# A change to a kernel

A Trainium2 kernel in raw Bass. Each change is traced through the code before it is run; then its result is given, and at the end why.

## The inputs

From the reference program:

~~~python
kernel_name = 'mk_early_fusion_embed_d1_tok_img256_r4_2f1540'
~~~

The reference program's inputs, by name, type and shape:

~~~text
x: float32 [16, 64, 56, 56]
x_txt: int32 [16, 77]
pos_S: int32 [77]
L0_tok_W1: float32 [576, 64]
L0_tok_b1: float32 [64]
L0_tok_W2: float32 [64, 576]
L0_tok_b2: float32 [576]
L0_tok_W3: float32 [576, 64]
L0_tok_b3: float32 [64]
L0_txt_emb_table: float32 [16, 64]
L0_txt_input_weight: float32 [1]
L0_txt_position_weight: float32 [1]
L0_txt_ln1_w: float32 [6, 64]
L0_txt_ln1_b: float32 [6, 64]
L0_txt_ln2_w: float32 [6, 64]
L0_txt_ln2_b: float32 [6, 64]
L0_txt_w1: float32 [6, 64, 256]
L0_txt_b1: float32 [6, 256]
L0_txt_w2: float32 [6, 256, 64]
L0_txt_b2: float32 [6, 64]
L0_txt_lnf_w: float32 [64]
L0_txt_lnf_b: float32 [64]
L0_attn_t: float32 [4]
L0_attn_w_qkv: float32 [64, 384]
L0_attn_mem_kv: float32 [2, 4, 32, 4]
L0_attn_w_out: float32 [128, 64]
L0_attn_b_out: float32 [64]
L0_attn_g_out: float32 [64]
L0_attn_g_pre: float32 [64]
L0_ffn_gate_w: float32 [64, 8]
L0_ffn_gate_b: float32 [8]
L0_ffn_w1: float32 [8, 64, 256]
L0_ffn_b1: float32 [8, 256]
L0_ffn_w2: float32 [8, 256, 64]
L0_ffn_b2: float32 [8, 64]
~~~

## The kernel

This version passes the check below. Parts that the changes do not touch are left out, as marked.

~~~python
from contextlib import ExitStack
import concourse.bass as bass
from concourse import mybir
F32 = mybir.dt.float32
I32 = mybir.dt.int32
ALU = mybir.AluOpType
ACT = mybir.ActivationFunctionType
AX = mybir.AxisListType.X
P = 128
C = 64
NB = 16
HW = 56
# ... lines 13 to 15 left out
N = IMG + SEQ
TOK = NB * N
# ... lines 18 to 26 left out
HALFS = HEADS // 2 * SEQ
FF = 256
# ... lines 29 to 32 left out
CP = N // CH
AH, AD, MEM = 4, 32, 4
HID = AH * AD
NP = -(-CH // 2)
KW = 4 * CP
E = 8
CAP = -(-(5 * TOK) // (4 * E))
ST = 504
SP_ = 126
# ... lines 42 to 47 stand in the diff
FMAX = 3.4028234663852886e38
CX = C + E + 1
QW = HID + E
YP = 7
assert CH * CP == N and NP <= 16
assert CLEARS * P * 357 == SLOTS * RW
def early_fusion(nc, x_pad, x_txt, pos_ids, tw1, tb1, tw2, tb2, tw3, tb3, emb, iw, pw, ln1w, ln1b, ln2w, ln2b,
                 fw1, fb1, fw2, fb2, wqkv, memk, memv, wout, bout, gout, gpre, gate, gateb_d, ew1, eb1, ew2, eb2,
# ... lines 56 to 61 stand in the diff
    slots_f = slots_d.rearrange("t c -> (t c)")
    with ExitStack() as ctx:
        def sb(name, shape, dt=F32):
            return ctx.enter_context(nc.sbuf_tensor(name, shape, dt))
        def sem(name):
            return ctx.enter_context(nc.semaphore(name))
        PS = ctx.enter_context(nc.psum_tensor("PS", [P, 8, 512], F32))
        ident = sb("ident", [P, P])
        spare = sb("spare", [P, 16])
        spare2 = sb("spare2", [1, 48])
        halfneg = sb("halfneg", [P, 2 * CH])
# ... lines 73 to 79 stand in the diff
        ONER = sb("ONER", [P, CP])
        memk_s = sb("memk_s", [P, MEM])
        NKR = [sb(f"NKR{i}", [P, HID]) for i in range(2)]
        VM = sb("VM", [MEM, HID + 1])
        V = [sb(f"V{i}", [CP, 4, HID + 1]) for i in range(2)]
        BD = sb("BD", [P, P])
        wout_s = sb("wout_s", [P, CX])
        bout_s = sb("bout_s", [P, CX])
        gout_s = sb("gout_s", [CP, CX])
# ... lines 89 to 129 left out
        tw1s = sb("tw1s", [P, FF])
# ... lines 131 to 142 left out
        toki = sb("toki", [16, NB * SEQ], I32)
        tokf = sb("tokf", [16, NB * SEQ])
        vocab = sb("vocab", [P, 8])
        posi = sb("posi", [P, SEQ], I32)
# ... lines 147 to 162 left out
        ROW = [sb(f"ROW{i}", [CP, CH, RW]) for i in range(2)]
# ... lines 164 to 192 left out
        FX = [sb(f"FX{i}", [CP, CH]) for i in range(2)]
        LG = sb("LG", [CP, CH, E])
        D = sb("D", [CP, CH, E])
        EX = sb("EX", [CP, CH, E])
        CAND = sb("CAND", [CP, CH, E])
        OH = sb("OH", [CP, E, CH])
        SC = sb("SC", [CP, E, CH])
        PX = sb("PX", [CP, E, CH])
# ... lines 201 to 222 stand in the diff
            ptr_done pt_done pv_done ao_done aod softd ffw x2_tr x2_cp f1_mm gelu_done f2_mm f2_add
            emb_oh emb_mm embd wts xb_done passed_pe passed_dve passed_pool
            x_in0 x_in1 f_xc f_sq f_var f_pow f_xs f_xn f_xr fd f_tr f_trc f_km f_kmx f_nk f_nkr f_wrow f_em f_emt f_emc f_fx f_fy g_mm g_cp wqd q_g p_lx
# ... lines 226 to 239 stand in the diff
                  (bias_t[:], bias_d), (hmask[0:C, :], hmask_d[:, 0:HEADS // 2]), (hmask[C:P, :], hmask_d[:, HEADS // 2:HEADS]), (vocab[:], vocab_d), (toki[:], x_txt), (posi[:], pos_ids),
                  (tabs[:], table_d), (embs[:], emb), (iws[:, 0:1], iw), (iws[:, 1:2], pw), (gpre_s[:], gpre),
                  (WQ[:], wqkv), (memk_s[:], memk), (VM[:], memv), (wout_s[:, 0:C], wout), (bout_s[0:CP, 0:C], bout), (bout_s[CP:P, 0:C], bout[0:P - CP, :]),
                  (gateb[:], gateb_d), (centre[:], centre_d), (boutT_s[:, 0:CP], boutT), (boutT_s[:, CP:P], boutT[:, 0:P - CP]), (goutc_s[:], goutc),
                  (gout_s[:, 0:C], gout), (gate_s[:], gate), (BD[:], bd_d), (TRI[:], tri_d), (KEEP[:], keep_d), (DESC[:], desc_d),
                  (TKN[:], tokn_d), (lnw[:, 2, :], ln1w[0]), (lnw[:, 3, :], ln1b[0])]
        ALL_CONSTS = 16 * len(consts)
        UPPER = -4096
        def parts(ap):
            return ap.bitcast(mybir.dt.float32r)
        class Chain:
            def __init__(self, eng, s, base):
                self.eng, self.s, self.base, self.n = eng, s, base, 0
            def after(self, ins, own=False):
                self.n += 1
                ins.then_inc(self.s, 1)
                self.eng.wait_ge(self.s, self.base + self.n)
                if own:
                    self.eng.sem_inc(z["passed_dve"], 1)
# ... lines 259 to 262 left out
        def half_layers(eng, step):
# ... lines 264 to 286 left out
        def first(G, n):
            return isinstance(G, int) and G < n
# ... lines 289 to 292 left out
        def all_batches(eng, batch, halves=False):
            def kw(h):
                return dict(h=h) if halves else {}
            batch(-1, 1, grp=False, post1=False, post2=False, **kw(-1))
            batch(0, 0, post1=False, post2=False, **kw(0))
            batch(1, 1, post2=False, **kw(0))
            for k in range(NB // 2 - 2):
                for par in range(2):
                    batch(2 * k + 2 + par, par, **kw(k + 1))
            batch(NB - 2, 0, **kw(NB // 2 - 1))
            batch(NB - 1, 1, pre=False, **kw(NB // 2 - 1))
# ... lines 304 to 324 stand in the diff
        def _(sp):
            for dst, src in consts:
                sp.dma_start(dst, src).then_inc(z["consts"], 16)
            def load_tile(par, b, g):
                for half in range(2):
                    rows = slice(C * half, C * half + C)
                    sp.dma_start(PA[par][rows, :], x_pad[b, :, bass.ds(g * (ROWS * PW) + half, 10 * PW)]
                                 ).then_inc(pa_in[par], 16)
                    sp.dma_start(PB[par][rows, :], x_pad[b, :, bass.ds(g * (ROWS * PW) + 2 + half * PW, 8 * PW)]
                                 ).then_inc(pa_in[par], 16)
            def store_tile(i, par, b, g):
                sp.wait_ge(z["mix_out"], i + 1)
                sp.dma_start(h_f[bass.ds(b * (N * C) + g * (TT * C), TT * C)].rearrange("(a p f) -> p a f", a=2, p=TP),
# ... lines 338 to 343 stand in the diff
                             zeros[:, :]).then_inc(z["wts"], 16)
            for l in range(LAYERS):
                for n in range(PER_LAYER):
                    i = l * PER_LAYER + n
                    if n == HALF_STEPS - 1:
                        sp.wait_ge(z["ln_out"], 4 * l + 1)
                        for half in range(2):
                            sp.dma_start(tw1s[C * half:C * half + C, :], fw1[l]).then_inc(z["ffw"], 16)
# ... lines 352 to 376 left out
            def load_x(b, par):
                sp.dma_start(X[par][:, :, :].rearrange("p j c -> p (j c)"),
                             h_f[bass.ds(b * (N * C), N * C)].rearrange("(p f) -> p f", p=CP)).then_inc(x_in[par], 16)
            def store_h(b, par):
                sp.wait_ge(z["p_h2"], b + 1)
                sp.dma_start(out_f[bass.ds(b * (N * C), N * C)].rearrange("(p j c) -> p j c", p=CP, j=CH),
# ... lines 383 to 385 left out
            sp.wait_ge(z["f_xr"], 1)
            load_x(2, 0)
            for k in range(NB // 2 - 2):
                for d in range(1, 3):
                    sp.wait_ge(z["f_xr"], 2 * k + d + 1)
                    load_x(2 * k + d + 2, d % 2)
                    store_h(2 * k + d - 1, 1 - d % 2)
            sp.wait_ge(z["f_xr"], NB - 2)
# ... lines 394 to 433 stand in the diff
            def wait_first(s, value):
                pe.wait_ge(s, value)
                if not isinstance(value, int):
                    pe.sem_inc(z["passed_pe"], 1)
            def mm(o, w, r, start=True, stop=True):
                return nc.tensor.matmul(o, w, r, start=start, stop=stop)
            def views(par, half, c):
                pa = PA[par][:, :].rearrange("p (r w) -> p r w", w=PW)
                pb = PB[par][:, :].rearrange("p (r w) -> p r w", w=PW)
                r0 = 4 * half
# ... lines 444 to 448 left out
            def conv(i, par, rounds):
                pe.wait_ge(pa_in[par], 64 * rounds)
                for c in range(NCH):
                    for half in range(2):
                        last = mm(PS[C * half:C * half + C, 0, 0:HALF], w1c[:, c, :], views(par, half, c),
# ... lines 454 to 457 left out
            def gates(i, c0=0, c1=NCH):
                for c in range(c0, c1):
                    if c >= 4:
                        wait_first(z["tanh_done"], NCH * i + c - 2)
                    bank, o = gate_place(c)
                    for half in range(2):
                        rows = slice(C * half, C * half + C)
                        last = mm(PS[:, bank + half, o:o + HALF], w2c[rows, c, :], H1[rows, :])
                    last.then_inc(z["gate_mm"], 1)
            def mix(i):
                for c in range(NCH):
                    wait_first(z["prod_done"], NCH * i + c + 1)
                    for half in range(2):
                        last = mm(PS[C * half:C * half + C, 5, 0:HALF], w3c[:, c, :],
                                  TS[:, c, HALF * half:HALF * half + HALF], start=(c == 0), stop=(c == NCH - 1))
                last.then_inc(z["mix_mm"], 1)
            def turn_out(i):
                wait_first(z["mt_done"], i + 1)
                for r in range(2):
                    last = nc.tensor.transpose(PS[0:TP, 5, 256 + P * r:256 + P * r + P], MT[:, r::2], ident[:, :])
                last.then_inc(z["mt_tr"], 1)
            def text_turn(j, q):
                wait_first(z["v9_done"], j + 1)
                nc.tensor.transpose(PS[:, 0, 256:256 + SEQ], XB[q][:, :, :].rearrange("p a c -> p (a c)"),
                                    ident[0:SEQ, 0:SEQ]
                                    ).then_inc(z["t_done"], 1)
            def text_scores(j):
                pe.wait_ge(z["kx_done"], j + 1)
                pe.wait_ge(z["ao_done"], j + 1)
                for s in range(2):
                    rows = slice(C * s, C * s + C)
                    last = mm(PS[0:SEQ, 6 + s, 0:HALFS], XT[rows, :], KX[rows, :, :])
                last.then_inc(z["sc_done"], 1)
            def text_probs_turn(j):
                pe.wait_ge(z["exp_done"], j + 1)
                for h in range(HEADS):
                    s, o = h // 4, h % 4 * SEQ
                    last = nc.tensor.transpose(PS[0:SEQ, 6 + s, o:o + SEQ], PR[:, s, o:o + SEQ], ident[0:SEQ, 0:SEQ])
                last.then_inc(z["ptr_done"], 1)
            def text_values(j, q):
                pe.wait_ge(z["pt_done"], j + 1)
                for h in range(HEADS):
                    s, o = h // 4, h % 4 * SEQ
                    last = mm(PS[0:SEQ, 6, 384 + 9 * h:393 + 9 * h], PT[:, s, o:o + SEQ], V9[q][:, h, :])
# ... lines 502 to 504 left out
            for c in range(8):
                last = mm(PS[0:SEQ, 0, 0:C], poh[:, c, :], tabs[:, c, :], start=(c == 0), stop=(c == 7))
            for b in range(NB):
                last = mm(PS[0:SEQ, 1 + b // 8, C * (b % 8):C * (b % 8) + C], tokf[:, SEQ * b:SEQ * b + SEQ], embs[:, :])
            last.then_inc(z["emb_mm"], 1)
            pe.wait_ge(z["embd"], 4)
            def ffn_turn(k, g):
                wait_first(z["ln_out"], k * 2 + 2)
                for m in range(4):
                    last = nc.tensor.transpose(PS[:, 7, SEQ * m:SEQ * m + SEQ],
                                               XNt[:, GB * g + 2 * m:GB * g + 2 * m + 2, :].rearrange("p a c -> p (a c)"),
                                               ident[0:SEQ, 0:SEQ])
                last.then_inc(z["x2_tr"], 1)
            def ffn_up(k, f):
                for a in range(2):
                    rows = slice(C * a, C * a + C)
                    last = mm(PS[:, 6 + a, 0:HALFS], tw1s[rows, P * f:P * f + P], X2T[rows, :])
                last.then_inc(z["f1_mm"], 1)
            def ffn_down(k):
                pe.wait_ge(z["gelu_done"], k * 2 + 2)
                for n in range(GB):
                    for f in range(2):
                        last = mm(PS[0:SEQ, 6, C * n:C * n + C], GH[:, f, n % 2, SEQ * (n // 2):SEQ * (n // 2) + SEQ],
# ... lines 528 to 595 left out
            mm(PS[:, TA, 0:E], centre[:, :], gate_s[:, :])
            nc.tensor.transpose(PS[0:C, TB, 0:P], wout_s[:, 0:C], ident[:, :]).then_inc(z["g_mm"], 1)
            pe.wait_ge(z["g_cp"], 1)
            mm(PS[:, TA, 0:E + 1], WOT[:, :], GO[:, :])
            mm(PS[:, TB, 0:E + 1], boutT_s[:, :], GO[:, :]).then_inc(z["g_mm"], 1)
            pe.wait_ge(z["g_cp"], 2)
            def turn_x(n):
                for p in range(4 * n, min(4 * n + 4, NP)):
                    o = CP * (p - 4 * n)
                    last = nc.tensor.transpose(PS[:, T2, o:o + CP], XN[:, 2 * p:2 * p + 2, :].rearrange("p a c -> p (a c)"),
                                               ident[0:CP, 0:CP])
                last.then_inc(z["f_tr"], 1)
            def part_of(G, u, par, js, steps):
                for n, kinds in steps:
                    if n:
                        pe.wait_ge(z["q_st"], 4 * G + 2 * n)
                    for j in js:
                        half, kind = j % 2, kinds[j % 2]
                        p, rows, o = j // 2, slice(C * half, C * half + C), HID * (j % 4)
                        x = XNT[par][rows, CP * p:CP * p + CP]
                        if kind == "q":
                            last = mm(PS[0:CP, u, o:o + HID], x, WQ[rows, 0:HID])
                        elif kind == "k":
                            last = mm(PS[0:CP, 2, o:o + HID], x, WQ[rows, QW:QW + HID], start=False,
                                      stop=(n == 2 and j >= js[-1] - 1))
                        else:
                            last = mm(PS[0:CP, 3, o:o + HID], x, WQ[rows, QW + HID:QW + 2 * HID])
# ... lines 623 to 631 left out
            def key_shift(par, n):
                mm(PS[0:CP, 2, 0:HID * n].rearrange("p (n c) -> p n c", n=n), parts(ONER[:, :]),
                   parts(NKR[par][:, :]).unsqueeze(1).to_broadcast([P, n, HID]), stop=False)
# ... lines 635 to 644 left out
            def project_keys(b, par):
                G = NG * b
                key_shift(par, 4)
                for half in range(2):
                    if half:
                        pe.wait_ge(z["q_kh"], b + 1)
                    rows = slice(C * half, C * half + C)
                    for j in (half, 2 + half):
                        last = mm(PS[0:CP, 2, HID * j:HID * j + HID], XNT[par][rows, CP * (j // 2):CP * (j // 2) + CP],
                                  WQ[rows, QW:QW + HID], start=False, stop=(j == 3))
                    last.then_inc(z["q_mm"] if half else z["q_kh"], 1)
            def context(b, par, g):
# ... lines 657 to 660 left out
                for j in chunks(g):
                    last = mm(PS[:, CTX, 0:HID + 1], EK[u][:, j % 4, :], V[u][:, j % 4, :],
                              start=False, stop=(j == CH - 1))
                last.then_inc(z["q_ctx"], 1)
            def gate_x(par, g):
                for p in range(4 * g - 12, min(4 * g - 8, NP)):
                    mm(PS[0:CP, CTX, XO + 2 * E * p:XO + 2 * E * p + 2 * E], XNT[par][:, CP * p:CP * p + CP],
                       G2[:, :, :].rearrange("p a e -> p (a e)"), start=False, stop=False)
            def turn_q(b, par, g):
# ... lines 670 to 674 left out
                for j in chunks(g):
                    o = CP * (j % 4)
                    last = nc.tensor.transpose(PS[:, T2, o:o + CP], QN[u][:, j % 4, :], ident[0:CP, 0:CP])
                last.then_inc(z["q_tr"], 1)
            def keys(b, par, n):
# ... lines 680 to 684 left out
                for half, bank in ((0, TB), (1, TA)):
                    rows = slice(C * half, C * half + C)
                    last = mm(PS[:, bank, 0:w], WQ[rows, QW:QW + HID], XNT[par][rows, o:o + w])
                last.then_inc(z["f_km"], 1)
            def outputs(b, par, r):
# ... lines 690 to 694 left out
                for j in round_of(r):
                    last = mm(PS[0:CP, TA, CX * (j % YP):CX * (j % YP) + CX], QT[1 - par][:, CP * j:CP * j + CP], MM[:, :])
                last.then_inc(z["p_y"], 1)
            def batch(b, par, grp=True, pre=True, post1=True, post2=True):
                for g in range(NG):
                    if post1 and g == 0:
                        wait_first(z["p_cn"], b)
                        nc.tensor.transpose(PS[:, TA, 0:P], CN[:, :], ident[:, :]).then_inc(z["p_ct"], 1)
                    if grp and g + 1 < NG:
                        project(b, par, g + 1)
                    if post1 and g == 0:
                        pe.wait_ge(z["p_ctc"], b)
                        mm(PS[:, TA, 0:CX], CT[:, :], wout_s[:, :]).then_inc(z["p_m"], 1)
                    if post2 and g == 3:
                        pe.wait_ge(z["p_rt"], b - 1)
                        mm(PS[0:CP, TB, 0:E], TRI[:, :], RT[:, :], start=True, stop=False)
                        mm(PS[0:CP, TB, 0:E], ONES[0:CP, :], CR[:, :], start=False, stop=True).then_inc(z["p_tri"], 1)
# ... lines 712 to 726 left out
                    if grp and g == 0:
                        pe.wait_ge(z["f_emc"], b + 1)
                        mm(PS[:, CTX, 0:HID + 1], EMT[par][:, :], VM[:, :], start=True, stop=False)
# ... lines 730 to 737 left out
                    if pre and g == 6:
                        pe.wait_ge(z["f_nk"], b + 2)
                        mm(PS[0:2, TA, 0:P], NKP[:, :], ident[:, :]).then_inc(z["f_nkr"], 1)
                    if post1 and 1 <= g < 3:
                        outputs(b, par, 2 * g - 1)
                    if pre and 4 <= g < 6:
                        keys(b + 1, 1 - par, 2 * g - 7)
                    if pre and g == 6:
                        pe.wait_ge(z["f_wrow"], b + 2)
                        project_keys(b + 1, 1 - par)
# ... lines 748 to 785 stand in the diff
        def _(act):
            def fn(o, i, f, **kw):
                return nc.scalar.activation(o, i, f, **kw)
            def relu(i):
                act.wait_ge(z["conv_done"], i + 1)
                fn(H1[:, :], PS[:, 0, 0:HALF], ACT.Relu, bias=b1c[:, 0:1]).then_inc(z["relu_done"], 1)
            def tanhs(i, c0=0, c1=NCH):
                for c in range(c0, c1):
                    act.wait_ge(z["gate_mm"], NCH * i + min(c // 2 * 2 + 2, NCH))
                    m = C if c == NCH - 1 else P
                    bank, o = gate_place(c)
                    fn(S[0:m, c, :].rearrange("p (a f) -> p a f", a=2), PS[0:m, bank:bank + 2, o:o + HALF], ACT.Tanh,
                       bias=b2c[0:m, c:c + 1], scale=0.5).then_inc(z["tanh_done"], 1)
            def add_bias(i):
                act.wait_ge(z["mix_mm"], i + 1)
                fn(MT[:, :], PS[:, 5, 0:HALF], ACT.Identity, bias=b3c[:, 0:1]).then_inc(z["mt_done"], 1)
            def square_ln(n, b0=0, b1=NB):
                act.wait_ge(z["ln_xc"], n + 1)
                fn(TSQ[:, b0:b1, :], TC_[:, b0:b1, :], ACT.Square).then_inc(z["ln_sq"], 1)
            def next_hidden(i):
                relu(i + 1)
            def gelu(k, f):
                act.wait_ge(z["f1_mm"], k * 2 + f + 1)
                fn(GH[:, f, :, :], PS[:, 6:8, 0:HALFS], ACT.Gelu, bias=tb1s[:, f:f + 1]).then_inc(z["gelu_done"], 1)
            def chain_tanhs(i, k):
                tanhs(i, 0, 2)
                act.wait_ge(z["x2_tr"], k + 1)
                fn(X2T[:, :], PS[:, 7, 0:HALFS], ACT.Copy).then_inc(z["x2_cp"], 1)
# ... lines 814 to 819 left out
            def step(l, d, g, chain=True):
                k = l * 2 + d - 1
                b0 = GB * (1 - g)
                for t in range(HALF_STEPS):
# ... lines 824 to 833 left out
                    else:
                        j = text_at(l, d, tt)
                        act.wait_ge(z["t_done"], j + 1)
                        fn(XT[:, :], PS[:, 0, 256:256 + SEQ], ACT.Copy).then_inc(z["xt_done"], 1)
# ... lines 838 to 844 left out
                        fn(PR[:, :, :], SB_[:, :, :], ACT.Exp).then_inc(z["exp_done"], 1)
                        act.wait_ge(z["ptr_done"], j + 1)
                        fn(PT[:, :, :], PS[0:SEQ, 6:8, 0:HALFS], ACT.Copy).then_inc(z["pt_done"], 1)
# ... lines 848 to 862 left out
            def copy_x(b, par, n):
# ... lines 864 to 866 left out
                fn(XNT[par][:, o:o + w], PS[:, T2, 0:w], ACT.Copy).then_inc(z["f_trc"], 1)
            def copy_q(b, par, g):
                act.wait_ge(z["q_tr"], NG * b + g + 1)
                w = CP * len(chunks(g))
                fn(QT[par][:, 4 * CP * g:4 * CP * g + w], PS[:, T2, 0:w], ACT.Copy).then_inc(z["q_trc"], 1)
            def take_y(b, r):
# ... lines 873 to 875 left out
                fn(Y[:, YP * r:YP * r + n, :], y, ACT.Copy)
                fn(SQ2[:, YP * r:YP * r + n, :], y[:, :, 0:C], ACT.Square).then_inc(z["p_yb"], 1)
            def square_h2(par, j0, j1):
                for j in range(j0, j1):
                    last = fn(SQ3[:, j, :], ROW[par][:, j, 0:C], ACT.Square, bias=ms[:, j:j + 1], accum_out=vv3[:, j:j + 1])
                if j1 == CH:
                    last.then_inc(z["p_v2s"], 1)
            def residual(b, par, j0, j1):
                for j in range(j0, j1):
                    last = fn(XR[par][:, j, :], X[par][:, j, :], ACT.Identity, bias=XS_[par][:, 1, j:j + 1],
# ... lines 886 to 888 left out
            def take_kv(b, par, g):
# ... lines 890 to 895 left out
                fn(V[u][:, 0:n, 0:HID], PS[0:CP, 3, 0:HID * n].rearrange("p (n c) -> p n c", n=n), ACT.Copy
                   ).then_inc(z["q_v"], 1)
                fn(EK[u][:, 0:n, :], PS[0:CP, 2, 0:HID * n].rearrange("p (n c) -> p n c", n=n), ACT.Exp
                   ).then_inc(z["q_ek"], 1)
            def batch(b, par, grp=True, pre=True, post1=True, post2=True):
                for g in range(NG):
                    if grp and g == 0:
                        take_kv(b, par, 0)
                        act.wait_ge(z["f_emt"], b + 1)
                        fn(EMT[par][:, :], PS[0:MEM, TB, 0:P], ACT.Copy).then_inc(z["f_emc"], 1)
# ... lines 906 to 911 left out
                    if pre and g == 1:
                        act.wait_ge(z["f_xc"], b + 2)
                        fn(SQ[:, :, :], XC[:, :, :], ACT.Square).then_inc(z["f_sq"], 1)
                    if post2 and g == 3:
                        act.wait_ge(z["p_d"], b - 1)
                        fn(EX[:, :, :], D[:, :, :], ACT.Exp).then_inc(z["p_ex"], 1)
# ... lines 918 to 932 left out
                    if grp:
# ... lines 934 to 937 left out
                        fn(QE[u][:, 0:n, :], QS[u][:, 0:n, :], ACT.Exp).then_inc(z["q_exp"], 1)
                    if pre and g == 6:
                        act.wait_ge(z["f_nk"], b + 2)
                        fn(EM[:, :], memk_s[:, :], ACT.Exp, bias=NK[1 - par][:, :]).then_inc(z["f_em"], 1)
                    if post2 and g == 0:
                        square_h2(par, 20, CH)
                    if post1 and g == 6:
                        square_h2(1 - par, 7, 13)
            all_batches(act, batch)
# ... lines 947 to 974 stand in the diff
        def _(pool):
            gp = nc.gpsimd
            for n, s in enumerate(scat + e_sc):
                pool.dma_start(spare2[0:1, 8 * n:8 * n + 8], vocab_d[0:1, :]).then_inc(s, 16)
            pool.wait_ge(z["zeroed"], 1)
            def ln_power(n, b0=0, b1=NB):
                pool.wait_ge(z["ln_var"], n + 1)
                gp.tensor_tensor(strs[:, b0:b1], st2[:, b0:b1], halfneg[0:SEQ, b0:b1], ALU.pow).then_inc(z["ln_pow"], 1)
            ln_power(0)
            def step(l, d, g, chain=True):
# ... lines 985 to 987 left out
                for tt in range(GB):
# ... lines 989 to 992 left out
                    gp.tensor_copy(XB[q][:, :, :], XNt[:, b:b + 1, :].to_broadcast([SEQ, 2, C]))
                    gp.tensor_copy(V9[q][:, :, 0:HD], XNt[:, b, :].rearrange("p (h d) -> p h d", h=HEADS)
# ... lines 995 to 1000 left out
            def scatter(b, par, js):
                for j in js:
                    gp.indirect_dma_start(out=slots_d[:, :],
                                          out_offset=bass.IndirectOffsetOnAxis(ap=SLOT[par][:, j:j + 1], axis=0),
                                          in_=ROW[par][:, j, :], in_offset=None, bounds_check=SLOTS - 1,
                                          oob_is_err=False).then_inc(scat[par], 16)
            def batch(b, par, grp=True, pre=True, post1=True, post2=True):
                if post1:
                    pool.wait_ge(z["p_ss"], b)
                    gp.tensor_tensor(rr2[:, :], vv2[:, :], halfneg[0:CP, 0:CH], ALU.pow).then_inc(z["p_pow"], 1)
                if post2:
                    pool.wait_ge(z["p_slot"], b - 1)
                    scatter(b - 2, par, range(0, MOST))
                if post1:
                    pool.wait_ge(z["p_v3"], b)
                    gp.tensor_tensor(rr3[:, :], vv3[:, :], halfneg[0:CP, 0:CH], ALU.pow).then_inc(z["p_pw3"], 1)
                if post2:
                    scatter(b - 2, par, range(MOST, CH))
            MOST = 17
# ... lines 1020 to 1034 stand in the diff
            def bc(ap, shape):
                return ap.to_broadcast(shape)
            LNX = [SEQ, NB, C]
            def ln_centre(n, b0, b1):
                ch = Chain(dve, z["lnd"], n * LN_STEPS)
                ch.after(ve.reduce_sum(st1[:, b0:b1], XS[:, b0:b1, :], AX))
                ch.after(ve.tensor_scalar(st1[:, b0:b1], st1[:, b0:b1], -1.0 / C, None, ALU.mult))
                ve.tensor_tensor(TC_[:, b0:b1, :], XS[:, b0:b1, :], bc(st1[:, b0:b1].unsqueeze(2), [SEQ, b1 - b0, C]),
                                 ALU.add).then_inc(z["ln_xc"], 1)
# ... lines 1044 to 1080 left out
            def attend_out(j, b):
# ... lines 1082 to 1087 left out
                xs = XS[:, bass.ds(b, 1), :].rearrange("p o c -> p (o c)")
                ve.tensor_tensor(xs, xs, AO[:, :, :].rearrange("p h d -> p (h d)"), ALU.add).then_inc(z["ao_done"], 1)
            def softmax(j):
# ... lines 1091 to 1095 left out
                ve.tensor_tensor(s3, s3, bc(mx[:, :].unsqueeze(2), [SEQ, HEADS, SEQ]), ALU.subtract
# ... lines 1097 to 1109 left out
            for n, (s, v) in enumerate(credits):
# ... lines 1111 to 1121 left out
            ve.tensor_copy(parts(ONER[:, :]), ONES[:, :])
            for par in range(2):
                ve.tensor_copy(parts(NKR[par][:, :]), zeros[:, 0:HID])
# ... lines 1125 to 1220 left out
            for half in range(2):
                ve.tensor_copy(G2[C * half:C * half + C, half, :], PS[C * half:C * half + C, TA, 0:E])
# ... lines 1223 to 1232 left out
            def queries(b, par, g, grp, post1):
# ... lines 1234 to 1246 left out
                if grp:
                    dve.wait_ge(z["q_gd"], count if before else 1)
                    ve.tensor_tensor(heads(QS[u], n), q4, bc(qm[:, 0:n, :].unsqueeze(3), [CP, n, AH, AD]),
                                     ALU.subtract).then_inc(z["q_sub"], 1)
# ... lines 1251 to 1262 left out
            def batch(b, par, grp=True, pre=True, post1=True, post2=True, h=0):
# ... lines 1264 to 1268 left out
                for g in range(NG):
# ... lines 1270 to 1280 left out
                    if pre and g == 6:
# ... lines 1282 to 1285 left out
                        cp.after(ve.tensor_scalar(NKP[:, 0:1].bitcast(I32), NK[1 - par][:, :].bitcast(I32), UPPER, None,
                                                  ALU.bitwise_and))
                        ve.tensor_tensor(NKP[:, 1:2], NK[1 - par][:, :], NKP[:, 0:1], ALU.subtract
                                         ).then_inc(z["f_nk"], 1)
                    if pre and g == 2:
                        if not (isinstance(b, int) and b < 0):
# ... lines 1292 to 1320 left out
                    if pre and g == 1:
# ... lines 1322 to 1326 left out
                        cp.after(ve.tensor_scalar(rr[:, :].bitcast(I32), vv[:, :].bitcast(I32), 1, None,
                                                  ALU.logical_shift_right))
                        cp.after(ve.tensor_scalar(rr[:, :].bitcast(I32), rr[:, :].bitcast(I32), -1.0, MAGIC, ALU.mult,
# ... lines 1330 to 1340 left out
                    if post2 and g == 2:
# ... lines 1342 to 1352 left out
                        ve.tensor_tensor(D[:, :, :], lg, bc(gs[:, 3, :].unsqueeze(2), [CP, CH, E]), ALU.subtract
# ... lines 1354 to 1395 left out
                    if post1 and g == 5:
# ... lines 1397 to 1405 left out
                        dve.wait_ge(z["q_g"], b)
                        ve.tensor_tensor(LG[:, :, :], XG[1 - par][:, :, :], Y[:, :, C:C + E], ALU.add)
                        ve.tensor_tensor(ms[:, :], fsp[:, :], Y[:, :, C + E], ALU.subtract).then_inc(z["p_ms"], 1)
                        dve.wait_ge(z["p_ms"], b)
                    if pre and g == 6:
                        dve.wait_ge(z["f_nkr"], b + 2)
                        ve.tensor_copy(parts(NKR[1 - par][0:2, 0:P]), PS[0:2, TA, 0:P]).then_inc(z["f_wrow"], 1)
                        assert cp.n == PRE, cp.n
# ... lines 1414 to 1436 stand in the diff
                ch = Chain(dve, z["ed"], (t - 2) * EXP)
                dve.wait_ge(e_in[r], rounds_of(t - 2, r))
                ve.tensor_scalar(t0[:, :], R[r][:, :, C + 3], 0.0, float(FAR), ALU.is_equal, ALU.mult)
                ch.after(ve.tensor_scalar(t1[:, :], R[r][:, :, C + 3], -1.0, None, ALU.add))
                dve.wait_ge(e_sc[r], 16 * (t - 2 - r) + 16)
                ve.tensor_tensor(IDX[r][:, :], t0[:, :], t1[:, :], ALU.add)
                dve.wait_ge(z["e_y"], t - 1)
                ve.tensor_tensor(YE[:, :, :], PS[0:SP_, 7, 0:4 * C].rearrange("p (j c) -> p j c", c=C),
                                 bc(R[r][:, :, C + 2:C + 3], XS4), ALU.mult).then_inc(z["e_yb"], 1)
                dve.wait_ge(z["e_yb"], t - 1)
                ch.after(ve.tensor_scalar(GE_[:, :, :], YE[:, :, :], -FMAX, None, ALU.is_ge))
                ve.tensor_tensor(EQ[:, :, :], YE[:, :, :], YE[:, :, :], ALU.is_equal)
                ch.after(ve.tensor_scalar(CE[:, :, :], YE[:, :, :], 1e4, -1e4, ALU.min, ALU.max))
                ch.after(ve.scalar_tensor_tensor(FM[:, :, :], YE[:, :, :], FMAX, GE_[:, :, :],
                                                 op0=ALU.is_le, op1=ALU.mult))
                ch.after(ve.tensor_tensor(CE[:, :, :], CE[:, :, :], EQ[:, :, :], ALU.mult), own=True)
                ch.after(ve.copy_predicated(CE[:, :, :], FM[:, :, :].bitcast(I32), YE[:, :, :]))
                ve.tensor_tensor(OE[r][:, :, :], CE[:, :, :], R[r][:, :, 0:C], ALU.add).then_inc(z["e_o"], 1)
                assert ch.n == EXP, ch.n
            all_tiles(dve, slot)
def kernel(**inputs):
# ... lines 1458 to 1467 left out
    def rows_of(w):
        w = w.reshape(C, 9, -1)
        o = np.zeros((P, NCH, w.shape[2]), f32)
        for c, taps in enumerate(pairs):
            for s, t in enumerate(taps):
# ... lines 1473 to 1477 left out
    for c, taps in enumerate(pairs):
        for s, t in enumerate(taps):
# ... lines 1480 to 1498 left out
    bias = (right + left).astype(f32).transpose(1, 0, 2).reshape(SEQ, 2, HALFS)
# ... lines 1500 to 1508 left out
    ins = dict(
# ... lines 1510 to 1519 left out
        goutc=g["L0_attn_g_out"][:, None], centre_d=np.tile(np.eye(C) - 1.0 / C, 2).astype(f32), ew1=np.concatenate([g["L0_ffn_w1"]] * 2, 1), eb1=g["L0_ffn_b1"].reshape(E, 2, P).transpose(0, 2, 1),
        ew2=g["L0_ffn_w2"].reshape(E, 2, P, C).transpose(0, 2, 1, 3), eb2=g["L0_ffn_b2"][:, :, None],
        ident_d=np.eye(P, dtype=f32), table_d=table, bias_d=bias, hmask_d=hmask, bd_d=bd, tri_d=tri,
# ... lines 1523 to 1525 left out
    for name, a in ins.items():
        a = np.ascontiguousarray(a)
        arrays["in_" + name] = a
        args[name] = nc.dram_tensor("in_" + name, a.shape, mybir.dt.from_np(a.dtype), kind="ExternalInput").ap()
    out = nc.dram_tensor("out_0", (NB, N, C), F32, kind="ExternalOutput").ap()
# ... lines 1531 to 1533 left out
~~~

## The check

Each version is built for the chip and then run in the instruction-level simulator with its race detector on. The run must end, and the outputs must be finite and agree with the reference within bounds. A version can fail by a data race, a semaphore race, a deadlock, NaN or inf, wrong values, a read of memory that it has not written, or a refusal by the build. The simulator fills memory that was never written with NaN and refuses most reads of bytes that still belong to an earlier tile.

## Change 1, to the kernel above

~~~diff
--- before.py
+++ after.py
@@ -42,6 +42,9 @@
 TILES_E = -(-CAP // ST)
 STRIDE = TILES_E * ST
 SLOTS = E * STRIDE
+PAIR = 2 * SP_
+LIVE = E * TILES_E
+WPK = FF + 2 * C + 3
 RW = C + 4
 CLEARS = LAYERS * NB
 FAR = 1 << 20
@@ -56,6 +59,7 @@
                  centre_d, boutT, goutc, ident_d, table_d, bias_d, hmask_d, bd_d, tri_d, keep_d, desc_d, vocab_d, tokn_d, out):
     h_d = nc.dram_tensor("h_scratch", (TOK, C), F32, kind="Internal").ap()
     slots_d = nc.dram_tensor("slots_scratch", (SLOTS, RW), F32, kind="Internal").ap()
+    experts_d = nc.dram_tensor("experts_scratch", (E, P, WPK), F32, kind="Internal").ap()
     h_f = h_d.rearrange("t c -> (t c)")
     out_f = out.rearrange("b n c -> (b n c)")
     out_rows = out.rearrange("b n c -> (b n) c")
@@ -73,7 +77,6 @@
         zeros = sb("zeros", [P, 357])
         XNT = [sb(f"XNT{i}", [P, NP * CP]) for i in range(2)]
         WQ = sb("WQ", [P, QW + 2 * HID])
-        WU = sb("WU", [P, FF])
         G2 = sb("G2", [P, 2, E])
         gpre_s = sb("gpre_s", [P, 1])
         KM = sb("KM", [P, 5])
@@ -201,22 +204,17 @@
         RT = sb("RT", [CP, E])
         SLOT = [sb(f"SLOT{i}", [CP, CH], I32) for i in range(2)]
         R = [sb(f"R{i}", [SP_, 4, RW]) for i in range(4)]
-        RX = [sb(f"RX{i}", [SP_, 4, 2, C]) for i in range(2)]
-        XE = [sb(f"XE{i}", [P, ST]) for i in range(2)]
-        HE = [sb(f"HE{i}", [P, 2, ST]) for i in range(2)]
+        RX = [sb(f"RX{i}", [SP_, 4, C]) for i in range(2)]
+        XE = [sb(f"XE{i}", [P, PAIR]) for i in range(2)]
+        HE = [sb(f"HE{i}", [P, 2, 2, PAIR]) for i in range(2)]
         YE, GE_, FM, CE, EQ = (QT[0][0:SP_, n * 4 * C:(n + 1) * 4 * C].rearrange("p (j c) -> p j c", c=C)
                                for n in range(5))
         OE = [sb(f"OE{i}", [SP_, 4, C]) for i in range(4)]
         t0 = sb("t0", [SP_, 4])
         t1 = sb("t1", [SP_, 4])
         IDX = [sb(f"IDX{i}", [SP_, 4], I32) for i in range(4)]
-        W1E = [sb(f"W1E{i}", [P, FF]) for i in range(2)]
-        W1H = [sb(f"W1H{i}", [P, FF]) for i in range(2)]
-        W1L = [sb(f"W1L{i}", [P, FF]) for i in range(2)]
-        W2E = [sb(f"W2E{i}", [P, 2, C]) for i in range(2)]
-        B1E = [sb(f"B1E{i}", [P, 2]) for i in range(2)]
-        B2E = [sb(f"B2E{i}", [C, 1]) for i in range(2)]
-        YTS = sb("YTS", [C, ST])
+        WE = [sb(f"WE{i}", [P, WPK]) for i in range(4)]
+        YTS = sb("YTS", [P, PAIR])
         names = """consts zeroed dinit
             pa_in0 pa_in1 conv_done relu_done gate_mm tanh_done prod_done mix_mm mix_out mt_done mt_tr st0 st1 h_text
             ln_xc ln_sq ln_var ln_pow ln_out lnd v9_done t_done kx_done xt_done sc_done soft_sub exp_done
@@ -226,14 +224,13 @@
             q_mm q_st q_kh q_ek q_v q_sub q_exp q_n q_tr q_trc q_gd q_ctx
             p_cn p_ct p_ctc p_m p_mc p_y p_yb p_yg p_ss p_pow p_yn p_h2 p_ms p_v2s p_v3 p_pw3
             p_lg p_d p_ex p_rt p_tri p_slot p_es p_t2 p1 p2 o_st s_sc0 s_sc1 crd
-            e_in0 e_in1 e_in2 e_in3 e_x e_xt e_xc e_h e_hm e_ym e_yc e_yb e_wu e_wp e_xu e_xp e_y e_o ed e_w0 e_w1 e_s0 e_s1 e_s2 e_s3""".split()
+            e_in0 e_in1 e_in2 e_in3 e_x e_xt e_xc e_h e_hm e_ym e_yc e_yb e_y e_o ed wpk e_s0 e_s1 e_s2 e_s3""".split()
         z = {n: sem(n) for n in names}
         block = ctx.enter_context(nc.Block())
         pa_in = [z["pa_in0"], z["pa_in1"]]
         stored = [z["st0"], z["st1"]]
         x_in = [z["x_in0"], z["x_in1"]]
         scat = [z["s_sc0"], z["s_sc1"]]
-        e_w = [z["e_w0"], z["e_w1"]]
         e_in = [z[f"e_in{i}"] for i in range(4)]
         e_sc = [z[f"e_s{i}"] for i in range(4)]
         consts = [(ident[:], ident_d), (w1c[:], tw1), (w2c[:], tw2), (w3c[:], tw3), (b1c[:], tb1), (b2c[:], tb2), (b3c[:], tb3),
@@ -304,21 +301,15 @@
             batch(NB, 0, grp=False, pre=False, **kw(NB // 2))
             batch(NB + 1, 1, grp=False, pre=False, post1=False, **kw(NB // 2))
         def all_tiles(eng, slot):
-            def expert(e, ep, h):
+            for q in range(4):
+                slot(q, q)
+            with eng.Fori(1, LIVE // 4) as k:
                 for q in range(4):
-                    slot(e * TILES_E + q, q, ep, h, new=True)
-                with eng.Fori(1, TILES_E // 4) as k:
-                    for q in range(4):
-                        slot(e * TILES_E + k * 4 + q, q, ep, h)
-            expert(0, 0, 0)
-            expert(1, 1, 0)
-            with eng.Fori(1, E // 2) as h:
-                for ep in range(2):
-                    expert(2 * h + ep, ep, h)
-            for q in range(2):
-                slot(E * TILES_E + q, q, 0, E // 2, new=True, live=False)
+                    slot(k * 4 + q, q)
+            for q in range(LIVE % 4 + 2):
+                slot(LIVE // 4 * 4 + q, q % 4, live=q < LIVE % 4)
         def rounds_of(t, q):
-            return 4 * (t - q) + 16
+            return 8 * (t - q) + 32
         def exists(t, n):
             return not isinstance(t, int) or t >= n
         @block.sync
@@ -338,6 +329,12 @@
                              OT[par][:, :, :, :].rearrange("p a r c -> p a (r c)")).then_inc(stored[par], 16)
             load_tile(0, 0, 0)
             load_tile(1, 1, 0)
+            W2_AT, B1_AT, B2_AT = FF, FF + 2 * C, FF + 2 * C + 2
+            sp.dma_start(experts_d[:, :, 0:FF], ew1).then_inc(z["wpk"], 16)
+            sp.dma_start(experts_d[:, :, W2_AT:B1_AT], ew2.rearrange("e p f c -> e p (f c)")).then_inc(z["wpk"], 16)
+            sp.dma_start(experts_d[:, :, B1_AT:B2_AT], eb1).then_inc(z["wpk"], 16)
+            for half in range(2):
+                sp.dma_start(experts_d[:, C * half:C * half + C, B2_AT:WPK], eb2).then_inc(z["wpk"], 16)
             sp.wait_ge(z["zeroed"], 1)
             def clear_slots(k):
                 sp.dma_start(slots_f[bass.ds(k * (P * 357), P * 357)].rearrange("(p f) -> p f", p=P),
@@ -394,40 +391,27 @@
             load_x(NB - 1, 1)
             for b in range(NB - 4, NB):
                 store_h(b, b % 2)
-            def load_w(e, par):
-                sp.dma_start(W1E[par][:, :], ew1[e]).then_inc(e_w[par], 16)
-                sp.dma_start(W2E[par][:, :, :], ew2[e]).then_inc(e_w[par], 16)
-                sp.dma_start(B1E[par][:, :], eb1[e]).then_inc(e_w[par], 16)
-                sp.dma_start(B2E[par][:, :], eb2[e]).then_inc(e_w[par], 16)
-            def load_r(t, q):
+            def load_r(i, q):
+                tile = i
+                e = i // TILES_E
+                if not isinstance(i, int) or i >= 4:
+                    sp.wait_ge(z["e_o"], i - 3)
                 sp.dma_start(R[q][:, :, :].rearrange("p j c -> p (j c)"),
-                             slots_f[bass.ds(t * (ST * RW), ST * RW)].rearrange("(p f) -> p f", p=SP_)
+                             slots_f[bass.ds(tile * (ST * RW), ST * RW)].rearrange("(p f) -> p f", p=SP_)
                              ).then_inc(e_in[q], 16)
-            load_w(0, 0)
-            load_w(1, 1)
+                sp.dma_start(WE[q][:, :], experts_d[e]).then_inc(e_in[q], 16)
+            sp.wait_ge(z["wpk"], 80)
             for par in range(2):
                 sp.wait_ge(scat[par], 16 * CH * (NB // 2) + 16)
             for q in range(4):
                 load_r(q, q)
-            tiles = E * TILES_E
-            with sp.Fori(0, E // 2 - 1) as e2:
-                for ep in range(2):
-                    e = 2 * e2 + ep
-                    with sp.Fori(0, TILES_E // 4) as k:
-                        for q in range(4):
-                            t = e * TILES_E + k * 4 + q
-                            sp.wait_ge(z["e_o"], t + 1)
-                            load_r(t + 4, q)
-                    load_w(e + 2, ep)
-            tail = (E - 2) * TILES_E
-            with sp.Fori(0, 2 * TILES_E // 4 - 1) as k:
+            with sp.Fori(1, LIVE // 4) as k:
                 for q in range(4):
-                    sp.wait_ge(z["e_o"], tail + k * 4 + q + 1)
-                    load_r(tail + k * 4 + q + 4, q)
-            sp.wait_ge(z["e_o"], E * TILES_E - 3)
-            load_r(E * TILES_E - 4, 0)
+                    load_r(k * 4 + q, q)
+            for q in range(LIVE % 4):
+                load_r(LIVE // 4 * 4 + q, q)
             for q in range(4):
-                sp.wait_ge(e_sc[q], 64 * (tiles // 4) + 16)
+                sp.wait_ge(e_sc[q], 64 * ((LIVE + 3 - q) // 4) + 16)
             sp.wait_ge(z["o_st"], 16 * NB + 16)
         @block.tensor
         def _(pe):
@@ -748,38 +732,38 @@
                         wait_first(z["f_em"], b + 2)
                         nc.tensor.transpose(PS[0:MEM, TB, 0:P], EM[:, :], ident[:, :]).then_inc(z["f_emt"], 1)
             all_batches(pe, batch)
-            def slot(t, q, ep, h, new=False, live=True):
-                if exists(t, 1) and (live or q < 1):
-                    w = 1 - ep if new and q < 1 else ep
-                    if new and q == 1:
-                        pe.wait_ge(e_w[ep], 64 * h + 64)
-                        pe.wait_ge(z["e_wp"], 2 * h + ep + 1)
+            def slot(t, q, live=True):
+                up = live or t == LIVE
+                w = WE[(q + 3) % 4]
+                if exists(t, 1) and up:
+                    pe.wait_ge(e_in[(q + 3) % 4], rounds_of(t - 1, (q + 3) % 4) if q else rounds_of(t - 1, 3))
                     pe.wait_ge(z["e_xc"], t)
                     for f in range(2):
-                        for n, w1 in enumerate((W1H, W1L)):
-                            last = mm(PS[:, 2 + 2 * (1 - q % 2) + f, 0:ST], parts(w1[w][:, P * f:P * f + P]),
-                                      parts(XE[1 - q % 2][:, :]), start=(n == 0), stop=(n == 1))
+                        for a in range(2):
+                            rows = slice(C * a, C * a + C)
+                            last = mm(PS[:, 2 + 2 * (1 - q % 2) + a, 256 * f:256 * f + PAIR], w[rows, P * f:P * f + P],
+                                      XE[1 - q % 2][rows, :])
                     last.then_inc(z["e_hm"], 1)
                 if exists(t, 2):
                     if exists(t, 3):
                         pe.wait_ge(z["e_yb"], t - 2)
                     wait_first(z["e_yc"], t - 1)
-                    for k4 in range(4):
-                        last = nc.tensor.transpose(PS[0:SP_, 7, C * k4:C * k4 + C],
-                                                   YTS[:, SP_ * k4:SP_ * k4 + SP_], ident[0:C, 0:C])
+                    for p in range(2):
+                        last = nc.tensor.transpose(PS[0:SP_, 7, P * p:P * p + P], YTS[:, SP_ * p:SP_ * p + SP_], ident[:, :])
                     last.then_inc(z["e_y"], 1)
                 if live:
-                    wait_first(z["e_xp"], t + 1)
-                    for k4 in range(4):
-                        last = nc.tensor.transpose(PS[:, q % 2, SP_ * k4:SP_ * k4 + SP_],
-                                                   RX[q % 2][:, k4, :, :].rearrange("p a c -> p (a c)"),
+                    wait_first(z["e_x"], t + 1)
+                    for p in range(2):
+                        last = nc.tensor.transpose(PS[:, q % 2, SP_ * p:SP_ * p + SP_],
+                                                   RX[q % 2][:, 2 * p:2 * p + 2, :].rearrange("p a c -> p (a c)"),
                                                    ident[0:SP_, 0:SP_])
                     last.then_inc(z["e_xt"], 1)
-                if exists(t, 1) and (live or q < 1):
+                if exists(t, 1) and up:
                     for f in range(2):
-                        pe.wait_ge(z["e_h"], 2 * t - 1 + f)
-                        last = mm(PS[0:C, 6, 0:ST], W2E[w][:, f, :], HE[1 - q % 2][:, f, :], start=(f == 0),
-                                  stop=(f == 1))
+                        wait_first(z["e_h"], 2 * t - 1 + f)
+                        for a in range(2):
+                            last = mm(PS[C * a:C * a + C, 6, 0:PAIR], w[:, FF + C * f:FF + C * f + C],
+                                      HE[1 - q % 2][:, f, a, :], start=(f == 0), stop=(f == 1))
                     last.then_inc(z["e_ym"], 1)
             all_tiles(pe, slot)
         @block.scalar
@@ -947,28 +931,27 @@
             def normalise(t, q):
                 act.wait_ge(e_in[q], rounds_of(t, q))
                 for k4 in range(4):
-                    last = fn(RX[q % 2][:, k4, 1, :], R[q][:, k4, 0:C], ACT.Identity, bias=R[q][:, k4, C:C + 1],
+                    last = fn(RX[q % 2][:, k4, :], R[q][:, k4, 0:C], ACT.Identity, bias=R[q][:, k4, C:C + 1],
                               scale=R[q][:, k4, C + 1:C + 2])
                 last.then_inc(z["e_x"], 1)
-            def slot(t, q, ep, h, new=False, live=True):
+            def slot(t, q, live=True):
                 if exists(t, 2):
                     act.wait_ge(z["e_ym"], t - 1)
                     if exists(t, 3):
                         act.wait_ge(z["e_y"], t - 2)
-                    w = 1 - ep if new and q < 2 else ep
-                    fn(YTS[:, :], PS[0:C, 6, 0:ST], ACT.Identity, bias=B2E[w][:, 0:1]).then_inc(z["e_yc"], 1)
-                if exists(t, 1) and (live or q < 1):
-                    w = 1 - ep if new and q < 1 else ep
-                    if new and q == 1:
-                        act.wait_ge(e_w[ep], 64 * h + 64)
+                    fn(YTS[:, :], PS[:, 6, 0:PAIR], ACT.Identity, bias=WE[(q + 2) % 4][:, FF + 2 * C + 2:WPK]
+                       ).then_inc(z["e_yc"], 1)
+                if exists(t, 1) and (live or t == LIVE):
                     act.wait_ge(z["e_hm"], t)
                     for f in range(2):
-                        fn(HE[1 - q % 2][:, f, :], PS[:, 2 + 2 * (1 - q % 2) + f, 0:ST], ACT.Relu,
-                           bias=B1E[w][:, f:f + 1]).then_inc(z["e_h"], 1)
+                        bank = 2 + 2 * (1 - q % 2)
+                        fn(HE[1 - q % 2][:, f, :, :], PS[:, bank:bank + 2, 256 * f:256 * f + PAIR], ACT.Relu,
+                           bias=WE[(q + 3) % 4][:, FF + 2 * C + f:FF + 2 * C + f + 1]).then_inc(z["e_h"], 1)
                 if live:
                     act.wait_ge(z["e_xt"], t + 1)
-                    fn(parts(XE[q % 2][:, :]), PS[:, q % 2, 0:ST], ACT.Copy).then_inc(z["e_xc"], 1)
-                    normalise(t + 1, (q + 1) % 4)
+                    fn(XE[q % 2][:, :], PS[:, q % 2, 0:PAIR], ACT.Copy).then_inc(z["e_xc"], 1)
+                    if not isinstance(t, int) or t + 1 < LIVE:
+                        normalise(t + 1, (q + 1) % 4)
             normalise(0, 0)
             all_tiles(act, slot)
         @block.gpsimd
@@ -1020,15 +1003,20 @@
             pool.wait_ge(z["wts"], 16 * CLEARS)
             all_batches(pool, batch)
             pool.wait_ge(z["o_st"], 16 * NB + 16)
-            with pool.Fori(0, E * TILES_E // 4) as k:
+            def scatter_out(t, q):
+                pool.wait_ge(z["e_o"], t + 1)
+                if not isinstance(t, int):
+                    pool.sem_inc(z["passed_pool"], 1)
+                for k4 in range(4):
+                    gp.indirect_dma_start(out=out_rows,
+                                          out_offset=bass.IndirectOffsetOnAxis(ap=IDX[q][:, k4:k4 + 1], axis=0),
+                                          in_=OE[q][:, k4, :], in_offset=None, bounds_check=TOK - 1,
+                                          oob_is_err=False).then_inc(e_sc[q], 16)
+            with pool.Fori(0, LIVE // 4) as k:
                 for q in range(4):
-                    pool.wait_ge(z["e_o"], k * 4 + q + 1)
-                    pool.sem_inc(z["passed_pool"], 1)
-                    for k4 in range(4):
-                        gp.indirect_dma_start(out=out_rows,
-                                              out_offset=bass.IndirectOffsetOnAxis(ap=IDX[q][:, k4:k4 + 1], axis=0),
-                                              in_=OE[q][:, k4, :], in_offset=None, bounds_check=TOK - 1,
-                                              oob_is_err=False).then_inc(e_sc[q], 16)
+                    scatter_out(k * 4 + q, q)
+            for q in range(LIVE % 4):
+                scatter_out(LIVE // 4 * 4 + q, q)
         @block.vector
         def _(dve):
             ve = nc.vector
@@ -1414,23 +1402,7 @@
             all_batches(dve, batch, halves=True)
             XS4 = [SP_, 4, C]
             EXP = 6
-            def slot(t, q, ep, h, new=False, live=True):
-                if live and new and q == 0:
-                    e = 2 * h + ep
-                    dve.wait_ge(e_w[ep], 64 * h + 64)
-                    ve.tensor_scalar(WU[:, 0:FF].bitcast(I32), W1E[ep][:, :].bitcast(I32), UPPER, None,
-                                     ALU.bitwise_and).then_inc(z["e_wu"], 1)
-                    dve.wait_ge(z["e_wu"], e + 1)
-                    ve.tensor_tensor(parts(W1L[ep][:, :]), W1E[ep][:, :], WU[:, 0:FF], ALU.subtract)
-                    ve.tensor_copy(parts(W1H[ep][:, :]), WU[:, 0:FF]).then_inc(z["e_wp"], 1)
-                if live:
-                    x = RX[q % 2]
-                    dve.wait_ge(z["e_x"], t + 1)
-                    ve.tensor_scalar(x[:, :, 0, :].bitcast(I32), x[:, :, 1, :].bitcast(I32), UPPER, None,
-                                     ALU.bitwise_and).then_inc(z["e_xu"], 1)
-                    dve.wait_ge(z["e_xu"], t + 1)
-                    ve.tensor_tensor(x[:, :, 1, :], x[:, :, 1, :], x[:, :, 0, :], ALU.subtract
-                                     ).then_inc(z["e_xp"], 1)
+            def slot(t, q, live=True):
                 if not exists(t, 2):
                     return
                 r = (q + 2) % 4
~~~

### Trace

1. Hunks in order.
   - Constants: `PAIR` = 252, `LIVE = E * TILES_E`, `WPK` = 256+128+3 = 387. New DRAM tensor `experts_d`. `WU` is removed.
   - `RX`, `XE`, `HE` and `YTS` are reshaped. The separate weight buffers become `WE[0..3]`.
   - Semaphores `e_wu e_wp e_xu e_xp e_w0 e_w1` go and `wpk` comes.
   - `all_tiles` becomes a single loop over tiles. `rounds_of` now counts 32 per round.
   - SP: packs the weights, has a new `load_r` with its loops, and a new final wait.
   - PE, ACT and DVE: new `slot`. Banks 0/1, 2 to 5, 6 and 7 are used in halves.
   - Pool: `scatter_out`.

2. Packing. Five DMAs add 16 each to `wpk` (ew1, ew2, eb1 and two for eb2), 80 in all, and SP runs `sp.wait_ge(z["wpk"], 80)` before the first read of `experts_d`. Columns are 0:256, 256:384, 384:386 and 386:387; the last is filled for both 64-row halves. The host arrays give E×P×FF after the concatenation, E×P×2×C, E×P×2 and E×C×1. All bytes of `WE` are thus written. The full-count rule of the Trainium skill's "DMA: Bandwidth & Descriptors" is met.

3. Load counts. Each `load_r` adds 16+16 to `e_in[q]`. For t=q, `rounds_of` gives 32; for t=4, q=0 it gives 64; for t=7, q=3 it gives 64. These agree. PE in slot t waits for tile t-1: t=4, q=0 gives `rounds_of(3, 3)` = 32, and t=5, q=1 gives `rounds_of(4, 0)` = 64. Correct.

4. Could a reload overwrite `WE[q]` or `R[q]` too early? Tile i waits `e_o >= i-3`, so tile i-4 has ended on DVE. That end follows `e_y`, which follows `e_yc` (the bias read), then `e_ym` and `e_h`. All readers of tile i-4 are finished, so the reload is ordered.

5. Double buffers.
   - `XE`: ACT in slot t writes parity t after waiting `e_hm >= t`, which covers the slot t-1 reader of tile t-2.
   - `HE`: ACT in slot t waits `e_ym >= t-1`, which covers the slot t-2 reader of tile t-3.
   - `RX`: `normalise(t+1)` comes after `e_xt >= t+1`, past the transpose of tile t-1.
   - `YTS`: ACT waits `e_y >= t-2` before it writes for tile t-2.

6. PSUM. The up products put row half a=0 in bank 2 or 4 and a=1 in bank 3 or 5, so different row tiles do not share a bank. The Trainium skill's "PSUM — Partial Sum Buffer" names that sharing as a collision. Both f parts open with start in one bank, but each is a single finished matmul, so cleared bits lose nothing. Bank 6 takes two partition halves, each accumulated over f; the halves lie in different quadrants. Column 256+252 = 508 fits in 512. Bank 6 is rewritten only after `e_yc >= t-1`, bank 7 after `e_yb >= t-2`. Banks 0/1 are rewritten in slot t+2, after `e_xc >= t+2` in the same slot. Banks 2 to 5 are rewritten after the `e_h` waits of slot t-2.

7. Layout. The transpose of `RX[:, 2p:2p+2, :]` puts part a at partitions 64a and pair p at columns 126p. After the down product, row half a and column block p hold part 2p+a. The transposes back to bank 7 at column 128p put it at 64(2p+a). DVE reads it with `(j c)`, so the order holds.

8. Phase change. PE no longer waits on `e_xp` from DVE. Could DVE still be reading banks 0/1 from the batches? `normalise(0, 0)` waits `e_in[0]`, whose load waits for every scatter on `scat[par]`, and each scatter waits `p_slot`. The last batch's DVE reads of the banks are in omitted lines; nothing printed shows one after `p_slot`.

9. Loop ends. N = HW²+SEQ is not fully printed, but E = 8 makes `LIVE` = 8·TILES_E, so `LIVE % 4` = 0 whatever TILES_E is. `all_tiles` runs four integer slots, then `eng.Fori(1, LIVE // 4)` with `slot(k * 4 + q, q)`, then `range(0 + 2)`: two slots with `live=False`, t = LIVE and LIVE+1. The last live tile, LIVE-1, is therefore always inside the Fori at k = LIVE/4 - 1, q = 3. The upper bound is exclusive: the old `sp.Fori(0, E // 2 - 1)` loaded `e + 2` up to expert 7.

10. Does ACT ask for a tile after the last? Its guard is `if not isinstance(t, int) or t + 1 < LIVE:`. In the loop t is a register expression, so the first half is true in every trip and the call is always emitted. In trip k = 1, q = 3 it is `normalise(8, 0)`, needing `e_in[0] >= 96`, which the load of tile 8 supplies. In the last trip, q = 3, it is `normalise(LIVE, 0)`, needing `e_in[0] >= 8*LIVE + 32`.

11. What does SP supply? Tile 0, then k = 1 to LIVE/4 - 1, then `range(LIVE % 4)`, which is empty. `e_in[0]` gets LIVE/4 rounds of 32, that is 8·LIVE. The wait lacks 32. The old SP stream had one extra load, `load_r(E * TILES_E - 4, 0)` after `e_o >= E*TILES_E - 3`, which supplied exactly the additional round that the unconditional `normalise(t + 1, ...)` wanted. The diff removes that load. No other printed line increments `e_in[0]`.

12. Consequence. ACT stands in the last `normalise` and never reaches slots LIVE and LIVE+1. There it would produce `e_h` for tile LIVE-1 and `e_yc` for tiles LIVE-2 and LIVE-1. PE stops at `wait_first(z["e_yc"], LIVE - 1)`; DVE stops for `e_y`. `e_o` stays at LIVE-2. Pool stops at its wait for `e_o >= LIVE-1`, and SP stops at the `e_sc` waits. No engine can release ACT.

13. Remaining places. SP's final wait is 64·(LIVE/4)+16 for each q, matching four scatters of 16 per tile plus the initial 16. No printed line waits on the added `passed_pe` increments.

14. Weighing. The ring reuse, banks and layout close. The unsatisfied wait on `e_in[0]` is met on every schedule at the end of the tile loop, with no race found earlier. The forecast is a hang.

Verdict before the run: it deadlocks (chance of passing: 4 in 100).

### Result

The version was refused by the build.

~~~text
ValueError: Your last dimension for experts_scratch ap.ap=[[49536, 8], [387, 64]] isn't contiguous! This results in O(n) DMAs for 1 element each. Fix or silence with `dma_start(..., allow_slow_non_contiguous=True)` or `with nc.allow_non_contiguous_dma(reason=...)`, which add [1, 1] padding
  line 1503, in kernel: early_fusion(nc, out=out, **args)
  line 315, in early_fusion: @block.sync
  line 337, in _: sp.dma_start(experts_d[:, C * half:C * half + C, B2_AT:WPK], eb2).then_inc(z["wpk"], 16)
~~~

## Trying a fix

The message names the destination on `experts_scratch`: 49536 = 128 * 387 steps experts and 387 steps rows over 64 rows. The slice `B2_AT:WPK` is 386:387, one column, so its last dimension disappears and neighbouring elements lie 387 apart. The new `eb2` packing line with `WPK = FF + 2 * C + 3` set this off; the other three packed slices have 256, 128 and 2 adjacent columns. The repair must give `eb2` a run of adjacent elements: two equal columns from the host, `WPK` of 388, and a one-column bias slice on ACT. This leaves the packing and its count of 80 alone. Steps 10 and 11 also hold: the last `normalise` lacks a load, so one spare round on `e_in[0]` is restored, reading tile `LIVE - 4`.

~~~diff
--- before.py
+++ after.py
@@ -45,5 +45,5 @@
 PAIR = 2 * SP_
 LIVE = E * TILES_E
-WPK = FF + 2 * C + 3
+WPK = FF + 2 * C + 4
 RW = C + 4
 CLEARS = LAYERS * NB
@@ -393,6 +393,6 @@
                 store_h(b, b % 2)
             def load_r(i, q):
-                tile = i
-                e = i // TILES_E
+                tile = i - 4 if isinstance(i, int) and i >= LIVE else i
+                e = tile // TILES_E
                 if not isinstance(i, int) or i >= 4:
                     sp.wait_ge(z["e_o"], i - 3)
@@ -411,4 +411,5 @@
             for q in range(LIVE % 4):
                 load_r(LIVE // 4 * 4 + q, q)
+            load_r(LIVE, 0)
             for q in range(4):
                 sp.wait_ge(e_sc[q], 64 * ((LIVE + 3 - q) // 4) + 16)
@@ -940,5 +941,5 @@
                     if exists(t, 3):
                         act.wait_ge(z["e_y"], t - 2)
-                    fn(YTS[:, :], PS[:, 6, 0:PAIR], ACT.Identity, bias=WE[(q + 2) % 4][:, FF + 2 * C + 2:WPK]
+                    fn(YTS[:, :], PS[:, 6, 0:PAIR], ACT.Identity, bias=WE[(q + 2) % 4][:, FF + 2 * C + 2:FF + 2 * C + 3]
                        ).then_inc(z["e_yc"], 1)
                 if exists(t, 1) and (live or t == LIVE):
@@ -1491,5 +1492,5 @@
         gate=g["L0_ffn_gate_w"], gateb_d=rep(g["L0_ffn_gate_b"], CP), boutT=rep(g["L0_attn_b_out"], CP).T,
         goutc=g["L0_attn_g_out"][:, None], centre_d=np.tile(np.eye(C) - 1.0 / C, 2).astype(f32), ew1=np.concatenate([g["L0_ffn_w1"]] * 2, 1), eb1=g["L0_ffn_b1"].reshape(E, 2, P).transpose(0, 2, 1),
-        ew2=g["L0_ffn_w2"].reshape(E, 2, P, C).transpose(0, 2, 1, 3), eb2=g["L0_ffn_b2"][:, :, None],
+        ew2=g["L0_ffn_w2"].reshape(E, 2, P, C).transpose(0, 2, 1, 3), eb2=np.repeat(g["L0_ffn_b2"][:, :, None], 2, axis=2),
         ident_d=np.eye(P, dtype=f32), table_d=table, bias_d=bias, hmask_d=hmask, bd_d=bd, tri_d=tri,
         keep_d=keep.reshape(CP, E * CH), desc_d=desc, vocab_d=vocab, tokn_d=tokn)
~~~

The `eb2` slice now ends in two adjacent elements, and column 386 still holds the bias. The spare load waits for `e_o >= LIVE - 3`, so every reader of tile `LIVE - 4` is done, and it raises `e_in[0]` to the 8 * `LIVE` + 32 that ACT wants. `WE` grows by four floats in all. Risks left are the register division in `tile // TILES_E` and the removed DVE link at the phase change. A pass is somewhat likelier than not. Chance of passing: 60 in 100.

The patched version passed the check.

The run confirms the two-column `eb2` slice and the spare load together, in the simulator and not on a chip; neither was tested alone. The patch cures the refusal and keeps the packing. Its cost is a wider row and one repeated load of tile `LIVE - 4`; the last `normalise`, which the failing version also issues, still has no use for its result. The try says that the repair "must give `eb2` a run of adjacent elements", but the message also offers `allow_slow_non_contiguous=True` or `nc.allow_non_contiguous_dma`, so widening the slice was a choice. "`WE` grows by four floats in all" holds per partition only. `load_r(LIVE, 0)` fits only while `LIVE % 4` is 0, as here.

## Why change 1 failed

In raw Bass, as here, a `dma_start` pattern whose last dimension is not contiguous, as the message puts it, is refused unless it is allowed explicitly, on the call or by the surrounding context; that rule comes from the message. The Trainium skill's "DMA: Bandwidth & Descriptors" says that such a pattern lowers to one descriptor per element. Before the change `eb2[e]` went straight into its own `B2E` tile, and that load took no one-column slice of a wider DRAM row.

For the wait on `e_in[0]`, the rule is that a wait needs as many increments as it names.

On a chip. The build refuses this version, so no program exists and nothing reaches a chip.

The trace in hindsight. Step 2 missed the fault. It counted the five increments to 80 and noted the column range 386:387, then closed on "All bytes of `WE` are thus written". The columns and counts are right, but whether the builder accepts a one-column slice of a wider row was never asked.

Steps 9 to 12 describe a second fault, which the failing version never reached because the build stopped first. The arithmetic holds: in the last loop trip `normalise` needs 8·LIVE + 32 on `e_in[0]`, and the loads supply 8·LIVE. The patched version supplies the missing round with `load_r(LIVE, 0)`; no run showed the hang itself. Step 14 ranked this hang first although a refusal by the build precedes any run.

To carry over. When a change packs several arrays into one DRAM row, work out for each new DMA the last dimension after size-one dimensions drop: a one-column slice over several wider DRAM rows steps by the row width, and in raw Bass, as here, this builder refuses it in a `dma_start` unless it is allowed explicitly.
